# A change to a kernel

A Trainium2 kernel in raw Bass. Each change is traced through the code before it is run; then its result is given, and at the end why.

## The inputs

The reference program's inputs, by name, type and shape:

~~~text
x: float32 [1250, 512]
src: int32 [40000]
dst: int32 [40000]
edge_attr_128: float32 [40000, 128]
edge_weight: float32 [40000]
L0_gnn_wc: float32 [512, 512]
L0_gnn_wn: float32 [512, 512]
L0_gnn_bias: float32 [512]
L1_gnn_Wq: float32 [2, 512, 512]
L1_gnn_bq: float32 [2, 512]
L1_gnn_Wk: float32 [2, 512, 512]
L1_gnn_Wv: float32 [2, 512, 512]
L1_gnn_Wo: float32 [2, 512, 512]
L1_gnn_bo: float32 [2, 512]
L1_gnn_W1: float32 [2, 256, 512]
L1_gnn_b1: float32 [2, 256]
L1_gnn_W2: float32 [2, 512, 256]
L1_gnn_b2: float32 [2, 512]
L1_gnn_g1: float32 [2, 512]
L1_gnn_beta1: float32 [2, 512]
L1_gnn_g2: float32 [2, 512]
L1_gnn_beta2: float32 [2, 512]
L1_gnn_ln_g: float32 [512]
L1_gnn_ln_b: float32 [512]
L2_gnn_W: float32 [512, 512]
L2_gnn_b: float32 [512]
L3_gnn_W_edge: float32 [128, 512]
L3_gnn_b_edge: float32 [512]
L3_gnn_eps: float32 []
L3_gnn_W1: float32 [512, 1024]
L3_gnn_b1: float32 [1024]
L3_gnn_g1: float32 [1024]
L3_gnn_be1: float32 [1024]
L3_gnn_W2: float32 [1024, 512]
L3_gnn_b2: float32 [512]
L3_gnn_g2: float32 [512]
L3_gnn_be2: float32 [512]
L3_gnn_gA: float32 [512]
L3_gnn_bA: float32 [512]
L3_gnn_M1: float32 [512, 1024]
L3_gnn_M2: float32 [1024, 512]
L3_gnn_gB: float32 [512]
L3_gnn_bB: float32 [512]
~~~

## The kernel

This version passes the check below. Parts that the changes do not touch are left out, as marked.

~~~python
import concourse.bass as bass
from concourse import mybir
F32 = mybir.dt.float32
F32R = mybir.dt.float32r
F16 = mybir.dt.float16
BF16 = mybir.dt.bfloat16
I32 = mybir.dt.int32
U32 = mybir.dt.uint32
U16 = mybir.dt.uint16
ALU = mybir.AluOpType
ACT = mybir.ActivationFunctionType
AX = mybir.AxisListType.X
P = 128
N = 1250
D = 512
E = 40000
NB = -(-N // P)
NP = NB * P
KC = D // P
# ... lines 20 to 22 left out
GT = 4
GE = GT * P
REC = 4
C3 = 417
# ... lines 27 to 35 left out
DH = D // H
# ... lines 37 to 39 left out
ED = 128
D2 = 2 * D
EPS = 1e-5
ARENA, ARENA_END = 16512, 229344
# ... lines 44 to 51 left out
    def then(self, ins):
        self.eng.wait_ge(self.sem, self.mark(ins))
class Region:
    def __init__(self, nc, start, end):
        self.nc, self.at, self.end = nc, start, end
    def take(self, name, shape, dt):
        size = {F32: 4, F32R: 4, I32: 4, U32: 4, F16: 2, BF16: 2, U16: 2}[dt]
        for n in shape[1:]:
            size *= n
        t = self.nc.alloc_sbuf_tensor_at(name, shape, dt, offset=self.at)
        self.at += -(-size // 32) * 32
        assert self.at <= self.end, (name, self.at, self.end)
        return t
class Norm:
    PIECES = 3
    def __init__(self, nc, r, name, n):
        self.n = n
        self.pieces = r.take(name + "_pieces", [P, n, self.PIECES, 6], F32)
        self.mean_var = r.take(name + "_mean_var", [P, n, 2], F32)
        self.var, self.dev = r.take(name + "_var", [P, n], F32), r.take(name + "_dev", [P, n], F32)
    def stats(self, dve, me, b, *rows):
        for j, piece in enumerate(rows):
# ... lines 74 to 84 stand in the diff
    def apply(self, dve, b, rows):
        return dve.tensor_scalar(rows, rows, self.mean_var[:, b, 0:1], self.dev[:, b:b + 1], ALU.subtract, ALU.mult)
def gate(eng, sem, value, passed):
    eng.wait_ge(sem, value)
    eng.sem_inc(passed, 1)
def last_rows(b):
    return min(P, N - b * P)
def row_of(vector):
    return vector.rearrange("(o n) -> o n", o=1).to_broadcast([P, vector.shape[0]])
def constants(nc, k):
    made = nc.alloc_semaphore("const_made")
    with nc.Block() as block:
        @block.gpsimd
        def _(pool):
            pool.memset(k.ident[:], 0.0).then_inc(made, 1)
# ... lines 100 to 102 left out
            pool.affine_select(out=k.ident[:], in_=k.ident[:], compare_op=ALU.not_equal, fill=1.0,
# ... lines 104 to 117 left out
            pool.tensor_copy(k.ident16[:], k.ident[:]).then_inc(made, 1)
            pool.tensor_scalar(k.pad_rows[:], k.pad_rows[:], float(last_rows(NB - 1)), 1.0, ALU.is_ge, ALU.mult).then_inc(made, 1)
# ... lines 120 to 141 left out
def sort_edges(nc, k, a):
    S = nc.alloc_semaphore
# ... lines 144 to 146 left out
    x_loaded, w_loaded, x_transposed, xt_copied = S("x_loaded"), S("w0_loaded"), S("x_transposed"), S("xt_copied")
    dense_done, dense_copied, id_made = S("dense0_done"), S("beta_copied"), S("id_made")
    alpha_done, bias_loaded = S("alpha_done"), S("bias0_loaded")
# ... lines 150 to 167 left out
    bias = r.take("bias0", [P, D], F32)
    ps_off, ps_tot, ps_d = k.bank[:, 4, :], k.bank[:, 5, :], k.bank
    with nc.Block() as block:
        T, OFF, TOT, GRP, GS, M = range(6)
        @block.sync
        def _(sp):
# ... lines 174 to 180 left out
            sp.dma_start(wc[:], a.L0_gnn_wc.rearrange("(c p) n -> p c n", p=P)).then_inc(w_loaded, 16)
            sp.dma_start(wn[:], a.L0_gnn_wn.rearrange("(c p) n -> p c n", p=P)).then_inc(w_loaded, 16)
            sp.dma_start(bias[:], row_of(a.L0_gnn_bias)).then_inc(bias_loaded, 16)
# ... lines 184 to 195 left out
        def _(pool):
            pool.iota(k.rec[:, :, 3], pattern=[[1, EC]], base=0, channel_multiplier=EC,
                      allow_small_or_imprecise_dtypes=True).then_inc(id_made, 1)
            pool.wait_ge(id_made, 1)
            pool.wait_ge(pos_ready, 1)
            scatter_edges(pool, S, "scatter3", pos3, k.rec, stage, k.slots3_dram, P * NT3, scattered, prefilled)
        @block.vector
        def _(dve):
            me = Steps(nc, dve, "sort_dve")
            def place(bucket, nk, tiles, turn, to):
                def row(j):
# ... lines 207 to 214 left out
                dve.tensor_copy(row(T), counts[:, :, EC - 1]).then_inc(totals_ready, 1)
                dve.wait_ge(offsets_ready, 2 * turn)
# ... lines 217 to 267 left out
            dve.wait_ge(bias_loaded, 16)
            for b in range(NB):
                dve.wait_ge(dense_done, 2 * b + 1)
                me.then(dve.tensor_tensor(k.alpha[:, b, :], ps_d[:, 2 * b % 4, :], k.alpha[:, b, :], ALU.add))
                dve.tensor_tensor(k.alpha[:, b, :], k.alpha[:, b, :], bias[:], ALU.add).then_inc(alpha_done, 1)
# ... lines 273 to 290 left out
        def _(pe):
            def offsets(turn, nk):
                pe.wait_ge(totals_ready, turn)
# ... lines 294 to 303 left out
            pe.wait_ge(w_loaded, 32)
# ... lines 305 to 314 left out
        def _(act):
            for b in range(NB):
                act.wait_ge(x_transposed, b + 1)
                act.copy(xt[:, :, b * P:(b + 1) * P], ps_d[:, b % 4, :].rearrange("p (c n) -> p c n", c=KC)).then_inc(xt_copied, 1)
            for b in range(NB):
                act.wait_ge(dense_done, 2 * b + 2)
                act.copy(k.beta[:, b, :], ps_d[:, (2 * b + 1) % 4, :]).then_inc(dense_copied, 1)
def edge_matrices(nc, k):
    S = nc.alloc_semaphore
    acc_cleared, hots_built, chunk_done, added = S("acc_cleared"), S("hots_built"), S("chunk_done"), S("chunk_added")
# ... lines 325 to 332 left out
    with nc.Block() as block:
        @block.gpsimd
        def _(pool):
            pool.memset(acc_a, 0.0).then_inc(acc_cleared, 1)
            scatter_edges(pool, S, "scatter1", k.pos, k.rec, stage, k.slots_dram, P * NT, scattered, k.prefilled1)
        @block.sync
        def _(sp):
            for u in range(2):
                sp.wait_ge(scattered[u], 8 * EC)
            sp.dma_start(slots[:].rearrange("p t w -> p (t w)"), k.slots_dram.rearrange("(p t) w -> p (t w)", p=P)).then_inc(slots_back, 16)
            sp.wait_ge(slots_back, 16)
        @block.vector
        def _(dve):
# ... lines 346 to 356 left out
            def add(g, u):
                to = dve.value_load(k.place3[0:1, bass.ds(g, 1)], min_val=0, max_val=(NB - 1) * NP + 2 * C3)
                dve.wait_ge(added, g * 2 + 4)
                for c, acc in enumerate((acc_c, acc_a)):
                    dve.wait_ge(chunk_done, g * 2 + c + 5)
                    rows = acc[:, bass.ds(to, C3)]
# ... lines 363 to 378 left out
        def _(act):
            with act.Fori(0, NG3 // 2) as i:
                for u in range(2):
                    g = i * 2 + u
                    act.wait_ge(chunk_done, g * 2 + 2)
                    for j in range(GT):
                        act.wait_ge(hots_built, g * (GT + 1) + j + 1)
                        for q in (1, 2) if j < 2 else (0, 1, 2):
                            last = act.activation(hot_dst[:, u, j, 1 + q, :], hot_dst[:, u, j, 0, :], ACT.Copy,
                                                  scale=k.slot_w[:, q, bass.ds(g * GT + j, 1)])
# ... lines 389 to 405 left out
def transpose_weights_of_edges(nc, k):
    S = nc.alloc_semaphore
    transposed, copied, stored, summed = S("at_transposed"), S("at_copied"), S("at_stored"), S("deg_summed")
    r = Region(nc, k.acc_end, ARENA_END)
    rows = r.take("at_rows", [P, 2, NP], F32)
    with nc.Block() as block:
        @block.tensor
        def _(pe):
            for s in range(NB):
                if s >= 2:
                    pe.wait_ge(copied, s - 1)
                for b in range(NB):
                    t = pe.transpose(k.bank[:, 4 * (s % 2) + b // 4, b % 4 * P:(b % 4 + 1) * P], k.acc_a[:, b, s * P:(s + 1) * P], k.ident[:])
                t.then_inc(transposed, 1)
        @block.scalar
        def _(act):
            for s in range(NB):
                act.wait_ge(transposed, s + 1)
                if s >= 2:
                    act.wait_ge(stored, 16 * (s - 1))
                act.copy(rows[:, s % 2, 0:2 * 512].rearrange("p (b n) -> p b n", n=512), k.bank[:, 4 * (s % 2):4 * (s % 2) + 2, :])
                act.copy(rows[:, s % 2, 2 * 512:NP], k.bank[:, 4 * (s % 2) + 2, 0:NP - 2 * 512]).then_inc(copied, 1)
        @block.sync
        def _(sp):
            for s in range(NB):
                sp.wait_ge(copied, s + 1)
                sp.dma_start(k.at_dram[s * P:(s + 1) * P, :], rows[:, s % 2, :]).then_inc(stored, 16)
                sp.wait_ge(stored, 16 * (s + 1))
        @block.vector
        def _(dve):
            dve.tensor_reduce(k.deg[:], k.acc_a[:], axis=AX, op=ALU.add).then_inc(summed, 1)
            dve.wait_ge(summed, 1)
def layer0(nc, k):
    S = nc.alloc_semaphore
    ct_transposed, ct_copied, gamma_done, y_done = S("ct_transposed"), S("ct_copied"), S("gamma_done"), S("y0_done")
    inv_ready, var_ready, dev_ready, x1_ready, x1_stored = S("inv0_ready"), S("var0_ready"), S("dev0_ready"), S("x1_ready"), S("x1_stored")
# ... lines 442 to 444 left out
    norm = Norm(nc, r, "norm0", NB)
# ... lines 446 to 470 left out
        def _(act):
            for s in range(NB):
                act.wait_ge(ct_transposed, s + 1)
                act.copy(k.ct[:, s, 0:2 * 512].rearrange("p (b n) -> p b n", n=512), k.bank[:, 3 * (s % 2):3 * (s % 2) + 2, :])
                act.copy(k.ct[:, s, 2 * 512:NP], k.bank[:, 3 * (s % 2) + 2, 0:NP - 2 * 512]).then_inc(ct_copied, 1)
            act.wait_ge(var_ready, 1)
            act.sqrt(norm.dev[:], norm.var[:]).then_inc(dev_ready, 1)
            for b in range(NB):
                act.wait_ge(x1t_done, b + 1)
                act.copy(k.x1t[:, :, b * P:(b + 1) * P], k.bank[:, b % 4, :].rearrange("p (c n) -> p c n", c=KC)).then_inc(x1t_copied, 1)
# ... lines 481 to 503 left out
        def _(sp):
            for b in range(NB):
                sp.wait_ge(x1_ready, b + 1)
                sp.dma_start(k.x1_dram[b * P:(b + 1) * P, :], y[:, b, :]).then_inc(x1_stored, 16)
            sp.wait_ge(x1_stored, 16 * NB)
WIDE = (0, C3, 2 * C3)
# ... lines 510 to 514 left out
    S = at.sem
    w_loaded, w_turned, w_copied = [S(f"wqkv_loaded{j}") for j in range(3)], S("wqkv_turned"), S("wqkv_copied")
# ... lines 517 to 548 left out
            def turn(j):
                pe.wait_ge(w_loaded[j], 16)
                for c in range(KC):
                    n = j * KC + c
                    if n >= 2:
                        pe.wait_ge(w_copied, n - 1)
                    turned(pe, k, n % 2, w_rows[:, j % 2], c, KC).then_inc(w_turned, 1)
# ... lines 556 to 626 left out
    plan = [("max", 0, b) for b in range(NB)] + [("turn", 0)]
# ... lines 628 to 639 left out
    S = nc.alloc_semaphore
# ... lines 641 to 643 left out
    rows = r.take("feature_rows", [P, 2, GT * ED], F32)
    parts = r.take("feature_parts", [P, 2, 2, GT * ED], F32R)
    share = NG // LAYERS
    before = l * share
# ... lines 648 to 654 left out
    def split(i, u, first=False):
# ... lines 656 to 681 left out
    S = at.sem
# ... lines 683 to 695 left out
    raw = r.take("raw", [P, W3], F32)
    inv = r.take("inv_s", [P, PIECE], F32)
    plan = score_plan()
    turns, bank_of = [], {}
    for item in plan:
# ... lines 701 to 705 left out
        def _(pool):
            gather_edge_features(nc, pool, r, k, a, l)
        @block.sync
        def _(sp):
            for h in range(H):
                u, p = h % 2, h // 2
                rows = slice(DH * u, DH * (u + 1))
                if h >= 2:
                    sp.wait_ge(st_done, 3 * NB * (h - 1))
                for j, (to, kind) in enumerate(((keys[0:DH, u, :], 2), (keys[DH:P, u, :], 3),
                                                (queries[0:DH, u, :], 0), (queries[DH:P, u, :], 0),
                                                (keys_more[0:DH, u, :], 2), (queries_more[0:DH, u, :], 1))):
                    sp.dma_start(to.bitcast(F32), k.qk_dram[kind, p, rows, :]).then_inc(loaded[u][j], 16)
# ... lines 719 to 737 left out
            def turn(h):
                pe.wait_ge(max_ready, h + 1)
                for i in range(2):
                    to = k.bank[0:3, next_bank("turn"), :].bitcast(BF16)
                    for b in range(5):
                        t = pe.transpose(to[:, b * P:(b + 1) * P], parts[:, 5 * i + b, :], k.ident16[:])
                    t.then_inc(max_turned, 1)
# ... lines 745 to 823 left out
                    dve.tensor_copy(queries_more[DH:DH + 3, h % 2, i * 5 * P:(i + 1) * 5 * P], k.bank[0:3, bank_of["turn", h, i], :].bitcast(BF16)[:, 0:5 * P]).then_inc(max_copied, 1)
# ... lines 825 to 854 left out
def finish_layer(nc, k, a, l, at):
    S = at.sem
    w_loaded, w_turned, w_copied = [S(f"wo12_loaded{j}") for j in range(3)], S("wo12_turned"), S("wo12_copied")
    o_done, o_added, f_done, f_added, h_done, h_copied = S("o_done"), S("o_added"), S("f_done"), S("f_added"), S("h_done"), S("h_copied")
    var_ready, dev_ready, x_ready = S("bn_var_ready"), S("bn_dev_ready"), S("bn_x_ready")
    r = Region(nc, at.temps, k.tail - 4 * KC * NP)
    rows = r.take("wo12_rows", [P, KC, D], F32)
# ... lines 862 to 864 left out
    norm = Norm(nc, r, "bn", KC)
    scale, shift = r.take("bn_scale", [P, KC], F32), r.take("bn_shift", [P, KC], F32)
    hid = r.take("hidden", [P, FF // P, NP], F32)
    FP = FF // P
    turns = [(0, c, KC, wo[:, c, :]) for c in range(KC)] + [(1, c, FP, w1[:, c, :]) for c in range(KC)] + [(2, c, KC, w2[:, c, :]) for c in range(FP)]
    with nc.Block() as block:
        @block.sync
        def _(sp):
            for j, (w, n, m) in enumerate(((a.L1_gnn_Wo, KC, D), (a.L1_gnn_W1, FP, D), (a.L1_gnn_W2, KC, FF))):
                if j:
                    sp.wait_ge(w_turned, 4 * j)
                sp.dma_start(rows[:, 0:n, 0:m], w[bass.ds(l, 1), :, :].rearrange("l (o p) i -> p (l o) i", p=P)).then_inc(w_loaded[j], 16)
        @block.tensor
        def _(pe):
# ... lines 879 to 886 left out
            def product(w, x, inputs, outputs, done, free):
# ... lines 888 to 904 left out
        def _(act):
# ... lines 906 to 910 left out
            for n in range(3 * FP):
                act.wait_ge(h_done, n + 1)
                c = WIDE[n % 3]
                act.activation(hid[:, n // 3, c:c + C3], k.bank[:, 2 + n % 4, 0:C3], ACT.Relu,
                               bias=at.vec[:, at.B1 + n // 3:at.B1 + n // 3 + 1]).then_inc(h_copied, 1)
# ... lines 916 to 940 left out
def layer1(nc, k, a):
    at = Names()
    at.sems = []
    def sem(name):
        at.sems.append(nc.alloc_semaphore(name))
        return at.sems[-1]
    at.sem = sem
    at.BO, at.G1, at.BETA1, at.B1, at.B2, at.G2, at.BETA2, at.NV = 4, 8, 12, 16, 18, 22, 26, 30
    r = Region(nc, k.shared_end, k.tail - 4 * KC * NP)
    at.agg = r.take("agg_t", [P, HP, NP], F32)
    at.val = r.take("val", [P, NB, HP, 3 * DH], F32)
    at.vec_rows = r.take("vec_rows", [at.NV, P], F32)
    at.vec = r.take("vec", [P, at.NV], F32)
    at.bq = r.take("bq8", [P, KC], F32)
    at.temps = r.at
# ... lines 956 to 961 left out
            def _(pool):
                for s in at.sems:
                    pool.sem_clear(s)
def layer2(nc, k, a):
    S = nc.alloc_semaphore
    turned_back, z_copied, x1_loaded, rows_loaded, w_loaded, at_loaded = (
        S("l1_turned_back"), S("z_copied"), S("x1_loaded"), [S(f"rows2_loaded{j}") for j in range(4)], S("w2_loaded"), S("at_loaded"))
    var_ready, dev_ready, x2_ready, x2t_done, x2t_copied = S("l2_var_ready"), S("l2_dev_ready"), S("x2_ready"), S("x2t_done"), S("x2t_copied")
# ... lines 970 to 979 left out
    gain, shift, bias, b_edge = (r.take(n, [P, D], F32) for n in ("ln_g_row", "ln_b_row", "l2_b_row", "b_edge_row"))
    dinv, has, root = r.take("dinv", [P, NB], F32), r.take("has_deg", [P, NB], F32), r.take("deg_dev", [P, NB], F32)
    norms = [Norm(nc, r, f"norm2{j}", NB) for j in range(3)]
    x = k.x3
    weights = Region(nc, k.tail, ARENA_END).take("at", [P, NB, NP], F32)
    with nc.Block() as block:
        @block.sync
        def _(sp):
            sp.dma_start(x[:], k.x1_dram.rearrange("(b p) f -> p b f", p=P)).then_inc(x1_loaded, 16)
            for j, (row, v) in enumerate(((shift, a.L1_gnn_ln_b), (gain, a.L1_gnn_ln_g), (bias, a.L2_gnn_b), (b_edge, a.L3_gnn_b_edge))):
                sp.dma_start(row[:], row_of(v)).then_inc(rows_loaded[j], 16)
            sp.dma_start(w[:], a.L2_gnn_W.rearrange("(c p) n -> p c n", p=P)).then_inc(w_loaded, 16)
            sp.dma_start(weights[:], k.at_dram.rearrange("(b p) n -> p b n", p=P)).then_inc(at_loaded, 16)
            for b in range(NB):
                sp.wait_ge(table_ready, b + 1)
                sp.dma_start(k.table_dram[b * P:(b + 1) * P, :], z[:, b, :]).then_inc(table_stored, 16)
            sp.wait_ge(table_stored, 16 * NB)
# ... lines 997 to 1042 left out
        def _(act):
            for b in range(NB):
                act.wait_ge(turned_back, b + 1)
                act.copy(z[:, b, :], k.bank[:, b % 4, :]).then_inc(z_copied, 1)
            act.wait_ge(deg_ready, 1)
            act.sqrt(root[:], root[:]).then_inc(deg_root, 1)
            for j in range(2):
                act.wait_ge(var_ready, j + 1)
                act.sqrt(norms[j].dev[:], norms[j].var[:]).then_inc(dev_ready, 1)
            for b in range(NB):
                act.wait_ge(x2t_done, b + 1)
                act.copy(xt[:, :, b * P:(b + 1) * P], k.bank[:, b % 4, :].rearrange("p (c n) -> p c n", c=KC)).then_inc(x2t_copied, 1)
            act.wait_ge(var_ready, 3)
            act.sqrt(norms[2].dev[:], norms[2].var[:]).then_inc(dev_ready, 1)
        @block.vector
        def _(dve):
# ... lines 1059 to 1069 left out
            dve.wait_ge(dev_ready, 1)
            norms[0].invert(dve, me)
            dve.wait_ge(rows_loaded[1], 16)
# ... lines 1073 to 1077 left out
            dve.wait_ge(dev_ready, 2)
            norms[1].invert(dve, me)
            for b in range(NB):
                norms[1].apply(dve, b, z[:, b, :]).then_inc(x2_ready, 1)
            for b in range(NB):
                dve.wait_ge(h_done, b + 1)
                dve.tensor_scalar(h[:, b, :], k.bank[:, 4 + b % 2, :], dinv[:, b:b + 1], None, ALU.mult).then_inc(h_scaled, 1)
# ... lines 1085 to 1093 left out
            dve.wait_ge(dev_ready, 3)
            norms[2].invert(dve, me)
            for b in range(NB):
                norms[2].apply(dve, b, x[:, b, :]).then_inc(x3_ready, 1)
WHOLE = (0,)
SPLIT = [j for j in range(GT) if j not in WHOLE]
def edge_messages(nc, k, a):
    S = nc.alloc_semaphore
    w_loaded, staged, got_x, got_e = S("we_loaded"), S("idx_staged"), [S(f"got_x{u}") for u in range(2)], [S(f"got_e{u}") for u in range(2)]
# ... lines 1103 to 1115 left out
    w_high, w_low = r.take("w_edge_high", [ED, D], F32R), r.take("w_edge_low", [ED, D], F32R)
    ident_r = r.take("ident_r", [P, P], F32R)
    agg = k.agg[:].rearrange("p b f -> p (b f)")
    features = k.features_dram.rearrange("l p n -> (l p) n")
    with nc.Block() as block:
        @block.sync
        def _(sp):
# ... lines 1123 to 1125 left out
            sp.dma_start(we[:], a.L3_gnn_W_edge).then_inc(w_loaded, 16)
# ... lines 1127 to 1144 left out
        def _(pe):
            def turn(i, u):
                pe.wait_ge(got_e[u], i * 16 + 16)
                for q in range(2):
                    for j in range(GT):
                        t = pe.matmul(k.bank[:, q, j * P:(j + 1) * P], ea[:, u, q, j, :], ident_r[:], start=True, stop=True)
                    t.then_inc(turned_e, 1)
            def embed(i, u):
                g = i * 2 + u
                pe.wait_ge(e_copied, g * 2 + 2)
                for j in range(GT):
                    pe.wait_ge(added_x, g * GT + GT + j + 1)
                    to, at = k.bank[:, 2 + j, :], slice(j * P, (j + 1) * P)
                    pe.matmul(to, et[:, u, 0, at], w_high[:], start=True, stop=False)
                    pe.matmul(to, et[:, u, 0, at], w_low[:], start=False, stop=False)
                    pe.matmul(to, et[:, u, 1, at], w_high[:], start=False, stop=True).then_inc(emb_done, 1)
# ... lines 1161 to 1188 left out
        def _(act):
            def copy_turned(i, u, first=False):
# ... lines 1191 to 1193 left out
                for q in range(2):
                    act.wait_ge(turned_e, g * 2 + q + 1)
                    act.copy(et[:, u, q, :], k.bank[:, q, :]).then_inc(e_copied, 1)
            def relu(i, u, first=False):
# ... lines 1198 to 1200 left out
                for j in range(GT):
                    act.wait_ge(added_x, g * GT + 2 * GT + j + 1)
                    to = whole[:, u, WHOLE.index(j), :] if j in WHOLE else high[:, u, SPLIT.index(j), :]
                    act.activation(to, msg[:, j, :], ACT.Relu).then_inc(relu_done, 1)
# ... lines 1205 to 1218 left out
        def _(dve):
            def lower(g, u, j):
                if j in WHOLE:
                    return
                dve.wait_ge(relu_done, g * GT + j + 1)
                dve.scalar_tensor_tensor(low[:, u, SPLIT.index(j), :], msg[:, j, :], 0.0, high[:, u, SPLIT.index(j), :].bitcast(F32), ALU.max, ALU.subtract).then_inc(low_done, 1)
            def add_x(i, u, first=False):
                g = i * 2 + u
                dve.wait_ge(got_x[u], i * (16 * GT) + 16 * GT)
                for j in range(GT):
# ... lines 1229 to 1234 left out
                    if j >= 2:
                        lower(g, u, j - 2)
                    elif not first:
                        lower(g - 1, 1 - u, j + 2)
# ... lines 1239 to 1242 left out
            def add_sum(i, u):
                g = i * 2 + u
                to = dve.value_load(k.blk[0:1, bass.ds(g, 1)], min_val=0, max_val=NB - 1) * D
                dve.wait_ge(summed, g + 1)
                dve.wait_ge(agg_added, g + 2)
                rows = agg[:, bass.ds(to, D)]
                dve.tensor_tensor(rows, k.bank[:, 6 + u, :], rows, ALU.add).then_inc(agg_added, 1)
            dve.sem_inc(added_x, 2 * GT)
            dve.memset(agg, 0.0).then_inc(agg_added, 2)
            dve.tensor_copy(ident_r[:], k.ident[:]).then_inc(w_split, 1)
            dve.wait_ge(w_loaded, 16)
            dve.tensor_copy(w_high[:], we[:]).then_inc(w_split, 1)
            dve.wait_ge(w_split, 2)
            dve.tensor_tensor(w_low[:], we[:], w_high[:].bitcast(F32), ALU.subtract).then_inc(w_split, 1)
# ... lines 1257 to 1261 left out
                add_sum(i, 0)
                one_hot(i + 1, 0)
                add_x(i + 1, 0)
                add_sum(i, 1)
                one_hot(i + 1, 1)
                add_x(i + 1, 1)
            lower(NG - 1, 1, GT - 2)
# ... lines 1269 to 1367 stand in the diff
        matrix, vectors = a.L3_gnn_W2, (a.L3_gnn_b2, a.L3_gnn_g2, a.L3_gnn_be2, a.L3_gnn_gA, a.L3_gnn_bA)
# ... lines 1369 to 1375 stand in the diff
                for b in range(NB):
                    sp.wait_ge(result, b + 1)
                    n = last_rows(b)
                    sp.dma_start(out[b * P:b * P + n, :], y[0:n, b, :]).then_inc(stored, 16)
# ... lines 1380 to 1472 stand in the diff
    k = Names()
    k.slots_dram = nc.dram_tensor("slots_dram", (P * NT, REC), F32).ap()
    k.slots3_dram = nc.dram_tensor("slots3_dram", (P * NT3, REC), F32).ap()
    k.at_dram = nc.dram_tensor("at_dram", (NP, NP), F32).ap()
    k.table_dram = nc.dram_tensor("table_dram", (NP, D), F32).ap()
    k.qk_dram = nc.dram_tensor("qk_dram", (4, HP, P, NP), F32).ap()
    k.features_dram = nc.dram_tensor("features_dram", (LAYERS, NG // LAYERS * P, 2 * GT * ED), F32).ap()
    k.x1_dram = nc.dram_tensor("x1_dram", (NP, D), F32).ap()
    k.bank = nc.alloc_psum_tensor("bank", [P, 8, 512], F32)
    r = Region(nc, ARENA, ARENA_END)
    k.ident = r.take("ident", [P, P], F32)
    k.before = r.take("before", [P, P], F32)
# ... lines 1485 to 1498 left out
    k.alpha = r.take("alpha", [P, NB, D], F32)
    k.beta = r.take("beta", [P, NB, D], F32)
# ... lines 1501 to 1509 left out
    k.tail = ARENA_END - 2 * 2 * NB * NP
    r = Region(nc, k.tail, ARENA_END)
# ... lines 1512 to 1520 left out
    layer1(nc, k, a)
    nc.clear_and_free_semaphores(nc.allocated_since(used))
    nc.all_engine_barrier()
    r = Region(nc, k.shared_end, ARENA_END)
    k.x3 = r.take("x3", [P, NB, D], F32)
    k.x3_end = r.at
    layer2(nc, k, a)
# ... lines 1528 to 1535 stand in the diff
    return k
_INS = ["x", "src", "dst", "edge_attr_128", "edge_weight", "L0_gnn_wc", "L0_gnn_wn", "L0_gnn_bias",
        "L1_gnn_Wq", "L1_gnn_bq", "L1_gnn_Wk", "L1_gnn_Wv", "L1_gnn_Wo", "L1_gnn_bo", "L1_gnn_W1", "L1_gnn_b1",
        "L1_gnn_W2", "L1_gnn_b2", "L1_gnn_g1", "L1_gnn_beta1", "L1_gnn_g2", "L1_gnn_beta2", "L1_gnn_ln_g", "L1_gnn_ln_b",
        "L2_gnn_W", "L2_gnn_b", "L3_gnn_W_edge", "L3_gnn_b_edge", "L3_gnn_eps", "L3_gnn_W1", "L3_gnn_b1", "L3_gnn_g1",
        "L3_gnn_be1", "L3_gnn_W2", "L3_gnn_b2", "L3_gnn_g2", "L3_gnn_be2", "L3_gnn_gA", "L3_gnn_bA", "L3_gnn_M1", "L3_gnn_M2",
        "L3_gnn_gB", "L3_gnn_bB"]
def kernel(**inputs):
# ... lines 1544 to 1553 left out
    out = nc.dram_tensor("out_0", (N, D), F32, kind="ExternalOutput").ap()
    program(nc, a, out)
    return run_bass_kernel_spmd(nc, [arrays], core_ids=[0]).results[0]["out_0"]
~~~

## The check

Each version is built for the chip and then run in the instruction-level simulator with its race detector on. The run must end, and the outputs must be finite and agree with the reference within bounds. A version can fail by a data race, a semaphore race, a deadlock, NaN or inf, wrong values, a read of memory that it has not written, or a refusal by the build. The simulator fills memory that was never written with NaN and refuses most reads of bytes that still belong to an earlier tile.

## Change 1, to the kernel above

~~~diff
--- before.py
+++ after.py
@@ -74,11 +74,11 @@
             me.mark(dve.bn_stats(self.pieces[:, b, j, :], piece))
         dve.wait_ge(me.sem, me.n)
         me.mark(dve.bn_aggr(self.mean_var[:, b, :], self.pieces[:, b, 0:len(rows), :]))
-    def variance(self, dve, me, ready):
+    def variance(self, dve, me, ready, first=0, end=None):
         dve.wait_ge(me.sem, me.n)
-        dve.tensor_scalar(self.var[:], self.mean_var[:, :, 1], EPS, None, ALU.add).then_inc(ready, 1)
-    def invert(self, dve, me):
-        me.then(dve.reciprocal(self.dev[:], self.dev[:]))
+        dve.tensor_scalar(self.var[:, first:end], self.mean_var[:, first:end, 1], EPS, None, ALU.add).then_inc(ready, 1)
+    def invert(self, dve, me, first=0, end=None):
+        me.then(dve.reciprocal(self.dev[:, first:end], self.dev[:, first:end]))
     def affine(self, dve, me, b, rows, gain, shift):
         me.then(dve.scalar_tensor_tensor(rows, rows, self.mean_var[:, b, 0:1], gain, ALU.subtract, ALU.mult))
         return dve.scalar_tensor_tensor(rows, rows, self.dev[:, b:b + 1], shift, ALU.mult, ALU.add)
@@ -1269,99 +1269,156 @@
             lower(NG - 1, 1, GT - 1)
             add_sum(NG // 2 - 1, 0)
             add_sum(NG // 2 - 1, 1)
+BATCHES = ((0, 4), (4, 8), (8, NB))
+def exact(pe, to, left, right, chunks):
+    for n, c in enumerate(chunks):
+        pe.matmul(to, left(0, c), right(0, c), start=(n == 0), stop=False)
+        pe.matmul(to, left(0, c), right(1, c), start=False, stop=False)
+        m = pe.matmul(to, left(1, c), right(0, c), start=False, stop=(n == len(chunks) - 1))
+    return m
 def widen(nc, k, a):
     S = nc.alloc_semaphore
-    eps_loaded, w_loaded, rows_loaded = S("eps_loaded"), S("w31_loaded"), S("rows31_loaded")
-    h_ready, h_turned, h_copied, wide_done, wide_added = S("h3_ready"), S("h3_turned"), S("h3_copied"), S("wide_done"), S("wide_added")
-    var_ready, dev_ready, scaled, gelu_done, g_turned, g_copied = (
-        S("wide_var_ready"), S("wide_dev_ready"), S("wide_scaled"), S("wide_gelu"), S("wide_turned"), S("wide_copied"))
-    r = Region(nc, k.agg_end, ARENA_END)
-    k.wide_t = r.take("wide_t", [P, 2 * KC, NP], F32)
+    eps_loaded, bias_loaded, vec_loaded = S("eps_loaded"), S("bias31_loaded"), S("vec31_loaded")
+    w_loaded, w_high, w_low = [S(f"w31_loaded{c}") for c in range(KC)], S("w31_high"), S("w31_low")
+    h_ready, h_turned, h_high, h_low = S("h3_ready"), S("h3_turned"), S("h3_high"), S("h3_low")
+    vec_turned, vec_copied, wide_done, wide_added = S("vec31_turned"), S("vec31_copied"), S("wide_done"), S("wide_added")
+    var_ready, dev_ready, scaled, turned_z, gelu_high, gelu_low = (
+        S("wide_var_ready"), S("wide_dev_ready"), S("wide_scaled"), S("wide_turned"), S("wide_gelu_high"), S("wide_gelu_low"))
+    r = Region(nc, k.wide_end, ARENA_END)
     wide = r.take("wide", [P, NB, D2], F32)
-    w = r.take("w31", [P, KC, D2], F32)
-    bias, gain, shift = (r.take(n, [P, D2], F32) for n in ("b31_row", "g31_row", "be31_row"))
-    ht = k.wide_t[:, 0:KC, :]
+    w = r.take("w31", [P, 2, KC, D2], F32R)
+    bias = r.take("b31_row", [P, D2], F32)
+    vec_rows, vec = r.take("vec31_rows", [4 * KC, P], F32), r.take("vec31", [P, 4 * KC], F32)
     one_eps = r.take("one_eps", [P, 1], F32)
     norm = Norm(nc, r, "norm31", NB)
+    raw = Region(nc, k.wide_end, ARENA_END).take("w31_raw", [P, KC, D2], F32)
+    gelu = Region(nc, k.x3_end, k.agg_end).take("gelu31", [P, 2, 512], F32)
     h = k.agg
+    plan = [("product", b) for b in range(NB)]
+    for n, (_, end) in enumerate(BATCHES):
+        for half in range(2):
+            at = min(end + 1 + half, NB) + 2 * KC * n + KC * half
+            plan[at:at] = [("turn", n, c) for c in range(KC * half, KC * half + KC)]
+    turns = [item[1:] for item in plan if item[0] == "turn"]
     with nc.Block() as block:
         @block.sync
         def _(sp):
             sp.dma_start(one_eps[:], row_of(a.L3_gnn_eps)).then_inc(eps_loaded, 16)
-            sp.dma_start(w[:], a.L3_gnn_W1.rearrange("(c p) n -> p c n", p=P)).then_inc(w_loaded, 16)
-            for row, v in ((bias, a.L3_gnn_b1), (gain, a.L3_gnn_g1), (shift, a.L3_gnn_be1)):
-                sp.dma_start(row[:], row_of(v)).then_inc(rows_loaded, 16)
+            for c in range(KC):
+                sp.dma_start(raw[:, c, :], a.L3_gnn_W1[c * P:(c + 1) * P, :]).then_inc(w_loaded[c], 16)
+            sp.dma_start(bias[:], row_of(a.L3_gnn_b1)).then_inc(bias_loaded, 16)
+            for j, v in enumerate((a.L3_gnn_g1, a.L3_gnn_be1)):
+                sp.dma_start(vec_rows[2 * KC * j:2 * KC * (j + 1), :], v.rearrange("(c p) -> c p", p=P)).then_inc(vec_loaded, 16)
+        @block.gpsimd
+        def _(pool):
+            for c in range(KC):
+                pool.wait_ge(w_high, c + 1)
+                pool.tensor_tensor(w[:, 1, c, :], raw[:, c, :], w[:, 0, c, :].bitcast(F32), ALU.subtract).then_inc(w_low, 1)
         @block.tensor
         def _(pe):
+            pe.wait_ge(vec_loaded, 32)
+            pe.transpose(k.bank[:, 7, 0:4 * KC], vec_rows[:], k.ident[0:4 * KC, 0:4 * KC]).then_inc(vec_turned, 1)
             for b in range(NB):
                 pe.wait_ge(h_ready, b + 1)
-                if b >= 2:
-                    pe.wait_ge(h_copied, b - 1)
+                if b >= 4:
+                    pe.wait_ge(h_low, b - 3)
                 for c in range(KC):
-                    t = pe.transpose(k.bank[:, b % 2, c * P:(c + 1) * P], h[:, b, c * P:(c + 1) * P], k.ident[:])
+                    t = pe.transpose(k.bank[:, b % 4, c * P:(c + 1) * P], h[:, b, c * P:(c + 1) * P], k.ident[:])
                 t.then_inc(h_turned, 1)
-            pe.wait_ge(w_loaded, 16)
-            for b in range(NB):
-                pe.wait_ge(h_copied, b + 1)
-                if b >= 2:
-                    pe.wait_ge(wide_added, b - 1)
-                for o in range(2):
-                    for c in range(KC):
-                        m = pe.matmul(k.bank[:, 4 + 2 * (b % 2) + o, :], ht[:, c, b * P:(b + 1) * P], w[:, c, o * D:(o + 1) * D],
-                                      start=(c == 0), stop=(c == KC - 1))
-                m.then_inc(wide_done, 1)
-            for b in range(NB):
-                pe.wait_ge(gelu_done, b + 1)
-                if b >= 2:
-                    pe.wait_ge(g_copied, b - 1)
-                for c in range(2 * KC):
-                    t = pe.transpose(k.bank[:, 2 * (b % 2) + c // 4, c % 4 * P:(c % 4 + 1) * P], wide[:, b, c * P:(c + 1) * P], k.ident[:])
-                t.then_inc(g_turned, 1)
+            pe.wait_ge(h_low, NB)
+            pe.wait_ge(w_low, KC)
+            pe.wait_ge(vec_copied, 1)
+            n = 0
+            for item in plan:
+                if item[0] == "product":
+                    b = item[1]
+                    if b >= 2:
+                        pe.wait_ge(wide_added, b - 1)
+                    for o in range(2):
+                        m = exact(pe, k.bank[:, 4 + 2 * (b % 2) + o, :], lambda q, c: k.wide_t[:, b, q, c, :],
+                                  lambda q, c: w[:, q, c, o * D:(o + 1) * D], range(KC))
+                    m.then_inc(wide_done, 1)
+                else:
+                    first, end = BATCHES[item[1]]
+                    pe.wait_ge(scaled, end)
+                    if n >= 4:
+                        pe.wait_ge(gelu_high, n - 3)
+                    for b in range(first, end):
+                        t = pe.transpose(k.bank[:, n % 4, (b - first) * P:(b - first + 1) * P], wide[:, b, item[2] * P:(item[2] + 1) * P], k.ident[:])
+                    t.then_inc(turned_z, 1)
+                    n += 1
         @block.scalar
         def _(act):
             for b in range(NB):
+                if b < KC:
+                    act.wait_ge(w_loaded[b], 16)
+                    act.copy(w[:, 0, b, :], raw[:, b, :]).then_inc(w_high, 1)
                 act.wait_ge(h_turned, b + 1)
-                act.copy(ht[:, :, b * P:(b + 1) * P], k.bank[:, b % 2, :].rearrange("p (c n) -> p c n", c=KC)).then_inc(h_copied, 1)
-            act.wait_ge(var_ready, 1)
-            act.sqrt(norm.dev[:], norm.var[:]).then_inc(dev_ready, 1)
-            for b in range(NB + 1):
-                if b < NB:
-                    act.wait_ge(scaled, b + 1)
-                    act.activation(wide[:, b, :], wide[:, b, :], ACT.Gelu).then_inc(gelu_done, 1)
-                if b:
-                    act.wait_ge(g_turned, b)
-                    act.copy(k.wide_t[:, :, (b - 1) * P:b * P], k.bank[:, 2 * ((b - 1) % 2):2 * ((b - 1) % 2) + 2, :]
-                             .rearrange("p o (c n) -> p (o c) n", c=KC)).then_inc(g_copied, 1)
+                act.copy(k.wide_t[:, b, 0, 0:KC, :], k.bank[:, b % 4, :].rearrange("p (c n) -> p c n", c=KC)).then_inc(h_high, 1)
+            for n, (batch, c) in enumerate(turns):
+                first, end = BATCHES[batch]
+                if c == 0:
+                    act.wait_ge(var_ready, batch + 1)
+                    act.sqrt(norm.dev[:, first:end], norm.var[:, first:end]).then_inc(dev_ready, 1)
+                act.wait_ge(turned_z, n + 1)
+                if n >= 2:
+                    act.wait_ge(gelu_low, n - 1)
+                wide_of = (end - first) * P
+                act.activation(gelu[:, n % 2, 0:wide_of], k.bank[:, n % 4, 0:wide_of], ACT.Gelu, bias=vec[:, 2 * KC + c:2 * KC + c + 1], scale=vec[:, c:c + 1])
+                act.activation(k.wide_t[:, first:end, 0, c, :], k.bank[:, n % 4, 0:wide_of].rearrange("p (b n) -> p b n", n=P), ACT.Gelu,
+                               bias=vec[:, 2 * KC + c:2 * KC + c + 1], scale=vec[:, c:c + 1]).then_inc(gelu_high, 1)
         @block.vector
         def _(dve):
             me = Steps(nc, dve, "widen_dve")
+            dve.wait_ge(vec_turned, 1)
+            dve.tensor_copy(vec[:], k.bank[:, 7, 0:4 * KC]).then_inc(vec_copied, 1)
             dve.wait_ge(eps_loaded, 16)
             me.then(dve.tensor_scalar(one_eps[:], one_eps[:], 1.0, None, ALU.add))
-            for b in range(NB):
-                dve.scalar_tensor_tensor(h[:, b, :], k.x3[:, b, :], one_eps[:], h[:, b, :], ALU.mult, ALU.add).then_inc(h_ready, 1)
-            dve.wait_ge(rows_loaded, 48)
-            for b in range(NB):
+            for b in range(NB + 1):
+                if b < NB:
+                    dve.scalar_tensor_tensor(h[:, b, :], k.x3[:, b, :], one_eps[:], h[:, b, :], ALU.mult, ALU.add).then_inc(h_ready, 1)
+                if b:
+                    dve.wait_ge(h_high, b)
+                    dve.tensor_tensor(k.wide_t[:, b - 1, 1, 0:KC, :], k.bank[:, (b - 1) % 4, :].rearrange("p (c n) -> p c n", c=KC),
+                                      k.wide_t[:, b - 1, 0, 0:KC, :].bitcast(F32), ALU.subtract).then_inc(h_low, 1)
+            dve.wait_ge(bias_loaded, 16)
+            def lower(n):
+                batch, c = turns[n]
+                first, end = BATCHES[batch]
+                dve.wait_ge(gelu_high, n + 1)
+                dve.tensor_tensor(k.wide_t[:, first:end, 1, c, :], gelu[:, n % 2, 0:(end - first) * P].rearrange("p (b n) -> p b n", n=P),
+                                  k.wide_t[:, first:end, 0, c, :].bitcast(F32), ALU.subtract).then_inc(gelu_low, 1)
+            n = 0
+            for item in plan:
+                if item[0] == "turn":
+                    lower(n)
+                    n += 1
+                    continue
+                b = item[1]
                 dve.wait_ge(wide_done, b + 1)
                 dve.tensor_tensor(wide[:, b, :].rearrange("p (o n) -> p o n", o=2), k.bank[:, 4 + 2 * (b % 2):6 + 2 * (b % 2), :],
                                   bias[:].rearrange("p (o n) -> p o n", o=2), ALU.add).then_inc(wide_added, 1)
                 dve.wait_ge(wide_added, b + 1)
                 norm.stats(dve, me, b, wide[:, b, 0:D], wide[:, b, D:D2])
-            norm.variance(dve, me, var_ready)
-            dve.wait_ge(dev_ready, 1)
-            norm.invert(dve, me)
-            for b in range(NB):
-                norm.affine(dve, me, b, wide[:, b, :], gain[:], shift[:]).then_inc(scaled, 1)
-            dve.wait_ge(scaled, NB)
+                for batch, (first, end) in enumerate(BATCHES):
+                    if b == end - 1:
+                        norm.variance(dve, me, var_ready, first, end)
+                        dve.wait_ge(dev_ready, batch + 1)
+                        norm.invert(dve, me, first, end)
+                        for j in range(first, end):
+                            norm.apply(dve, j, wide[:, j, :]).then_inc(scaled, 1)
 def narrow(nc, k, a, second, out):
     S, which = nc.alloc_semaphore, "ab"[second]
-    w_loaded, rows_loaded, done, added = S("w32_loaded" + which), S("rows32_loaded" + which), S("narrow_done" + which), S("narrow_added" + which)
+    w_loaded, w_high, w_low = [S(f"w32_loaded{j}" + which) for j in range(KC)], S("w32_high" + which), S("w32_low" + which)
+    rows_loaded, done, added = S("rows32_loaded" + which), S("narrow_done" + which), S("narrow_added" + which)
     var_ready, dev_ready, scaled, gelu_done = S("n_var_ready" + which), S("n_dev_ready" + which), S("n_scaled" + which), S("n_gelu" + which)
     result, stored = S("n_result" + which), S("out_stored" + which)
     r = Region(nc, k.wide_end, ARENA_END)
-    w = r.take("w32" + which, [P, 2 * KC, D], F32)
     y = r.take("y32" + which, [P, NB, D], F32)
+    w = r.take("w32" + which, [P, 2, 2 * KC, D], F32R)
     rows = [r.take(f"row32{which}{j}", [P, D], F32) for j in range(5)]
     norms = [Norm(nc, r, f"norm32{which}{j}", NB) for j in range(2)]
+    raw = Region(nc, k.wide_end, ARENA_END).take("w32_raw" + which, [P, 2 * KC, D], F32)
     if second:
         matrix, vectors = a.L3_gnn_M2, (a.L3_gnn_gB, a.L3_gnn_bB)
     else:
@@ -1369,7 +1426,8 @@
     with nc.Block() as block:
         @block.sync
         def _(sp):
-            sp.dma_start(w[:], matrix.rearrange("(c p) n -> p c n", p=P)).then_inc(w_loaded, 16)
+            for j in range(KC):
+                sp.dma_start(raw[:, 2 * j:2 * j + 2, :], matrix[2 * j * P:2 * (j + 1) * P, :].rearrange("(c p) n -> p c n", p=P)).then_inc(w_loaded[j], 16)
             for row, v in zip(rows, vectors):
                 sp.dma_start(row[:], row_of(v)).then_inc(rows_loaded, 16)
             if second:
@@ -1380,93 +1438,139 @@
                 sp.wait_ge(stored, 16 * NB)
         @block.tensor
         def _(pe):
-            pe.wait_ge(w_loaded, 16)
-            for b in range(NB):
-                if b >= 4:
-                    pe.wait_ge(added, b - 3)
-                for c in range(2 * KC):
-                    m = pe.matmul(k.bank[:, b % 4, :], k.wide_t[:, c, b * P:(b + 1) * P], w[:, c, :], start=(c == 0), stop=(c == 2 * KC - 1))
-                m.then_inc(done, 1)
+            pe.wait_ge(w_low, KC)
+            for b in range(NB):
+                if b >= 8:
+                    pe.wait_ge(added, b - 7)
+                exact(pe, k.bank[:, b % 8, :], lambda q, c: k.wide_t[:, b, q, c, :], lambda q, c: w[:, q, c, :], range(2 * KC)).then_inc(done, 1)
         @block.scalar
         def _(act):
-            act.wait_ge(var_ready, 1)
-            act.sqrt(norms[0].dev[:], norms[0].var[:]).then_inc(dev_ready, 1)
-            if not second:
-                for b in range(NB):
-                    act.wait_ge(scaled, b + 1)
-                    act.activation(y[:, b, :], y[:, b, :], ACT.Gelu).then_inc(gelu_done, 1)
-            act.wait_ge(var_ready, 2)
-            act.sqrt(norms[1].dev[:], norms[1].var[:]).then_inc(dev_ready, 1)
+            for j in range(KC):
+                act.wait_ge(w_loaded[j], 16)
+                act.copy(w[:, 0, 2 * j:2 * j + 2, :], raw[:, 2 * j:2 * j + 2, :]).then_inc(w_high, 1)
+            for n, (first, end) in enumerate(BATCHES):
+                act.wait_ge(var_ready, 2 * n + 1)
+                act.sqrt(norms[0].dev[:, first:end], norms[0].var[:, first:end]).then_inc(dev_ready, 1)
+                if not second:
+                    for b in range(first, end):
+                        act.wait_ge(scaled, b + 1)
+                        act.activation(y[:, b, :], y[:, b, :], ACT.Gelu).then_inc(gelu_done, 1)
+                act.wait_ge(var_ready, 2 * n + 2)
+                act.sqrt(norms[1].dev[:, first:end], norms[1].var[:, first:end]).then_inc(dev_ready, 1)
         @block.vector
         def _(dve):
             me = Steps(nc, dve, "narrow_dve" + which)
+            for j in range(KC):
+                dve.wait_ge(w_high, j + 1)
+                dve.tensor_tensor(w[:, 1, 2 * j:2 * j + 2, :], raw[:, 2 * j:2 * j + 2, :], w[:, 0, 2 * j:2 * j + 2, :].bitcast(F32), ALU.subtract).then_inc(w_low, 1)
             dve.wait_ge(rows_loaded, 16 * len(vectors))
-            for b in range(NB):
-                dve.wait_ge(done, b + 1)
-                other = k.agg[:, b, :] if second else rows[0][:]
-                dve.tensor_tensor(y[:, b, :], k.bank[:, b % 4, :], other, ALU.add).then_inc(added, 1)
-                dve.wait_ge(added, b + 1)
-                norms[0].stats(dve, me, b, y[:, b, :])
-            norms[0].variance(dve, me, var_ready)
-            dve.wait_ge(dev_ready, 1)
-            norms[0].invert(dve, me)
             gain, shift = (rows[0], rows[1]) if second else (rows[1], rows[2])
-            for b in range(NB):
-                norms[0].affine(dve, me, b, y[:, b, :], gain[:], shift[:]).then_inc(scaled, 1)
-            for b in range(NB):
-                if second:
-                    dve.wait_ge(scaled, b + 1)
-                else:
-                    dve.wait_ge(gelu_done, b + 1)
-                me.then(dve.tensor_tensor(y[:, b, :], y[:, b, :], k.x3[:, b, :], ALU.add))
-                norms[1].stats(dve, me, b, y[:, b, :])
-            norms[1].variance(dve, me, var_ready)
-            dve.wait_ge(dev_ready, 2)
-            norms[1].invert(dve, me)
-            for b in range(NB):
-                if second:
-                    norms[1].apply(dve, b, y[:, b, :]).then_inc(result, 1)
-                else:
-                    me.then(dve.scalar_tensor_tensor(k.agg[:, b, :], y[:, b, :], norms[1].mean_var[:, b, 0:1], rows[3][:], ALU.subtract, ALU.mult))
-                    dve.scalar_tensor_tensor(k.agg[:, b, :], k.agg[:, b, :], norms[1].dev[:, b:b + 1], rows[4][:], ALU.mult, ALU.add).then_inc(result, 1)
+            for n, (first, end) in enumerate(BATCHES):
+                for b in range(first, end):
+                    dve.wait_ge(done, b + 1)
+                    other = k.agg[:, b, :] if second else rows[0][:]
+                    dve.tensor_tensor(y[:, b, :], k.bank[:, b % 8, :], other, ALU.add).then_inc(added, 1)
+                    dve.wait_ge(added, b + 1)
+                    norms[0].stats(dve, me, b, y[:, b, :])
+                norms[0].variance(dve, me, var_ready, first, end)
+                dve.wait_ge(dev_ready, 2 * n + 1)
+                norms[0].invert(dve, me, first, end)
+                for b in range(first, end):
+                    norms[0].affine(dve, me, b, y[:, b, :], gain[:], shift[:]).then_inc(scaled, 1)
+                for b in range(first, end):
+                    if second:
+                        dve.wait_ge(scaled, b + 1)
+                    else:
+                        dve.wait_ge(gelu_done, b + 1)
+                    me.then(dve.tensor_tensor(y[:, b, :], y[:, b, :], k.x3[:, b, :], ALU.add))
+                    norms[1].stats(dve, me, b, y[:, b, :])
+                norms[1].variance(dve, me, var_ready, first, end)
+                dve.wait_ge(dev_ready, 2 * n + 2)
+                norms[1].invert(dve, me, first, end)
+                for b in range(first, end):
+                    if second:
+                        norms[1].apply(dve, b, y[:, b, :]).then_inc(result, 1)
+                    else:
+                        me.then(dve.scalar_tensor_tensor(k.agg[:, b, :], y[:, b, :], norms[1].mean_var[:, b, 0:1], rows[3][:], ALU.subtract, ALU.mult))
+                        dve.scalar_tensor_tensor(k.agg[:, b, :], k.agg[:, b, :], norms[1].dev[:, b:b + 1], rows[4][:], ALU.mult, ALU.add).then_inc(result, 1)
             dve.wait_ge(result, NB)
 def widen_again(nc, k, a):
     S = nc.alloc_semaphore
-    w_loaded, h_turned, h_copied, done, gelu_done = S("m1_loaded"), S("ha_turned"), S("ha_copied"), S("m_done"), S("m_gelu")
+    w_loaded, w_high, w_low = [S(f"m1_loaded{c}") for c in range(KC)], S("m1_high"), S("m1_low")
+    h_turned, h_high, h_low, done, gelu_high, gelu_low = S("ha_turned"), S("ha_high"), S("ha_low"), S("m_done"), S("m_gelu_high"), S("m_gelu_low")
     r = Region(nc, k.wide_end, ARENA_END)
-    w = r.take("m1_w", [P, KC, D2], F32)
-    ht = r.take("ha_t", [P, KC, NP], F32)
+    ht = r.take("ha_t", [P, NB, 2, KC, P], F32R)
+    w = r.take("m1_w", [P, 2, KC, D2], F32R)
+    gelu = r.take("m_gelu", [P, 2, 512], F32)
+    raw_at = k.wide_end + 4 * 2 * KC * P * (NB - 4)
+    raw = Region(nc, raw_at, ARENA_END).take("m1_raw", [P, KC, D2], F32)
+    pieces = [(batch, o) for batch in range(len(BATCHES)) for o in range(2 * KC)]
     with nc.Block() as block:
         @block.sync
         def _(sp):
-            sp.dma_start(w[:], a.L3_gnn_M1.rearrange("(c p) n -> p c n", p=P)).then_inc(w_loaded, 16)
+            for c in range(KC):
+                sp.dma_start(raw[:, c, :], a.L3_gnn_M1[c * P:(c + 1) * P, :]).then_inc(w_loaded[c], 16)
         @block.tensor
         def _(pe):
-            for b in range(NB):
+            def turn(b):
                 if b >= 2:
-                    pe.wait_ge(h_copied, b - 1)
+                    pe.wait_ge(h_low, b - 1)
                 for c in range(KC):
                     t = pe.transpose(k.bank[:, b % 2, c * P:(c + 1) * P], k.agg[:, b, c * P:(c + 1) * P], k.ident[:])
                 t.then_inc(h_turned, 1)
-            pe.wait_ge(w_loaded, 16)
-            pe.wait_ge(h_copied, NB)
-            for n in range(2 * KC * 3):
-                o, c = n // 3, WIDE[n % 3]
+            for b in range(NB - 4):
+                turn(b)
+            pe.wait_ge(w_low, KC)
+            for n, (batch, o) in enumerate(pieces):
+                first, end = BATCHES[batch]
+                if (batch, o) == (0, 1):
+                    for b in range(NB - 4, NB):
+                        turn(b)
+                pe.wait_ge(h_low, end)
                 if n >= 6:
-                    pe.wait_ge(gelu_done, n - 5)
-                for i in range(KC):
-                    m = pe.matmul(k.bank[:, 2 + n % 6, 0:C3], w[:, i, o * P:(o + 1) * P], ht[:, i, c:c + C3], start=(i == 0), stop=(i == KC - 1))
-                m.then_inc(done, 1)
+                    pe.wait_ge(gelu_high, n - 5)
+                exact(pe, k.bank[:, 2 + n % 6, 0:(end - first) * P], lambda q, c: w[:, q, c, o * P:(o + 1) * P],
+                      lambda q, c: ht[:, first:end, q, c, :], range(KC)).then_inc(done, 1)
         @block.scalar
         def _(act):
-            for b in range(NB):
+            def high_part(b):
                 act.wait_ge(h_turned, b + 1)
-                act.copy(ht[:, :, b * P:(b + 1) * P], k.bank[:, b % 2, :].rearrange("p (c n) -> p c n", c=KC)).then_inc(h_copied, 1)
-            for n in range(2 * KC * 3):
-                o, c = n // 3, WIDE[n % 3]
+                act.copy(ht[:, b, 0, :, :], k.bank[:, b % 2, :].rearrange("p (c n) -> p c n", c=KC)).then_inc(h_high, 1)
+            for b in range(NB - 4):
+                high_part(b)
+            for c in range(KC):
+                act.wait_ge(w_loaded[c], 16)
+                act.copy(w[:, 0, c, :], raw[:, c, :]).then_inc(w_high, 1)
+            act.wait_ge(w_low, KC)
+            for b in range(NB - 4, NB):
+                high_part(b)
+            for n, (batch, o) in enumerate(pieces):
+                first, end = BATCHES[batch]
                 act.wait_ge(done, n + 1)
-                act.activation(k.wide_t[:, o, c:c + C3], k.bank[:, 2 + n % 6, 0:C3], ACT.Gelu).then_inc(gelu_done, 1)
-            act.wait_ge(gelu_done, 2 * KC * 3)
+                if n >= 2:
+                    act.wait_ge(gelu_low, n - 1)
+                from_bank = k.bank[:, 2 + n % 6, 0:(end - first) * P]
+                act.activation(gelu[:, n % 2, 0:(end - first) * P], from_bank, ACT.Gelu)
+                act.activation(k.wide_t[:, first:end, 0, o, :], from_bank.rearrange("p (b n) -> p b n", n=P), ACT.Gelu).then_inc(gelu_high, 1)
+        @block.vector
+        def _(dve):
+            def low_part(b):
+                dve.wait_ge(h_high, b + 1)
+                dve.tensor_tensor(ht[:, b, 1, :, :], k.bank[:, b % 2, :].rearrange("p (c n) -> p c n", c=KC), ht[:, b, 0, :, :].bitcast(F32),
+                                  ALU.subtract).then_inc(h_low, 1)
+            for b in range(NB - 4):
+                low_part(b)
+            for c in range(KC):
+                dve.wait_ge(w_high, c + 1)
+                dve.tensor_tensor(w[:, 1, c, :], raw[:, c, :], w[:, 0, c, :].bitcast(F32), ALU.subtract).then_inc(w_low, 1)
+            for b in range(NB - 4, NB):
+                low_part(b)
+            for n, (batch, o) in enumerate(pieces):
+                first, end = BATCHES[batch]
+                dve.wait_ge(gelu_high, n + 1)
+                dve.tensor_tensor(k.wide_t[:, first:end, 1, o, :], gelu[:, n % 2, 0:(end - first) * P].rearrange("p (b n) -> p b n", n=P),
+                                  k.wide_t[:, first:end, 0, o, :].bitcast(F32), ALU.subtract).then_inc(gelu_low, 1)
+            dve.wait_ge(gelu_low, len(pieces))
 class Names:
     pass
 def program(nc, a, out):
@@ -1528,8 +1632,9 @@
     k.agg = r.take("agg", [P, NB, D], F32)
     k.agg_end = r.at
     edge_messages(nc, k, a)
+    k.wide_t = r.take("wide_t", [P, NB, 2, 2 * KC, P], F32R)
+    k.wide_end = r.at
     widen(nc, k, a)
-    k.wide_end = k.agg_end + 4 * 2 * KC * NP
     narrow(nc, k, a, False, None)
     widen_again(nc, k, a)
     narrow(nc, k, a, True, out)
~~~

### Trace

1. The diff, hunk by hunk.
 - `Norm.variance` and `Norm.invert` take `first, end` and slice `var`, `mean_var` and `dev`.
 - `BATCHES` and `exact` are new: three F32R products per chunk.
 - `widen` is rewritten. It has a split `w`, a split `k.wide_t`, `vec` in place of the gain and shift rows, `raw` over `wide`, `gelu` over `k.agg`, banks 0-3, 4-7 and 7, and a `plan` list driving PE and DVE, with `turns` driving ACT.
 - `narrow` gets a split `w`, `raw` over `y`, eight banks, and batches on `var_ready`/`dev_ready`.
 - `widen_again` gets a split `ht` and `w`, `raw` over the tail of `ht`, and `pieces` over banks 2-7.
 - `program` takes `k.wide_t` from `r` after `edge_messages`.

2. Constants: NB = 10, KC = 4, `BATCHES` = (0,4), (4,8), (8,10). The slices `first:end` match `mean_var[:, first:end, 1]`. The defaults keep the other callers whole.

3. Space. `x3` and `agg` take 20480 bytes each, and `wide_t` takes 10·2·8·128·4 = 81920. In `widen`, `wide` is 40960, `w` is 32768, `bias` is 4096, and the rest is 512+128+32+736+96+64+64 = 1632. That is 202336 above `k.shared_end`, whose value comes from lines left out. No total can be formed.

4. Do the overlays in `widen` hold? `raw` is 16384 bytes over `wide` blocks 0-3. The first write of `wide[:, 0, :]` waits on `wide_done` 1, which follows `pe.wait_ge(w_low, KC)`. Each `w_low` follows a Pool read of `raw`, itself behind `w_high`, so both readers are finished. `gelu` covers `agg` blocks 0 and 1. ACT first writes it after `turned_z`, which PE signals after `pe.wait_ge(h_low, NB)`, so the transposes of `h` are past. Later `narrow` writes `k.agg` before its second call reads it. These overlays close.

5. Can ACT read `vec` before DVE has copied it? ACT has no wait on `vec_copied`. PE does have `pe.wait_ge(vec_copied, 1)`, before every `turned_z`, and ACT waits `turned_z` before each activation that reads `vec`. The order is transitive. The transpose gives 16 columns: gain at `vec[:, c]`, shift at `vec[:, 8 + c]`. Bank 7 is rewritten by product 1, also after `vec_copied`.

6. Phase of `h`: PE for b = 4 waits `h_low` 1. DVE emits low 0 in its iteration 1, after `h_high` 1. ACT's copy b waits `h_turned` b+1, which needs `h_ready` b+1. At b = 9, PE waits `h_low` 6, given in DVE's iteration 6. DVE and ACT read one bank in turn, since low waits on high. This phase ends.

7. The `plan` list, by hand. It starts as p0..p9.
 - n = 0, half 0: `at` = min(5,10)+0+0 = 5, so t0-t3 go behind p4.
 - n = 0, half 1: `at` = min(6,10)+0+4 = 10. p5 sits at index 9, so t4-t7 go behind p5.
 - Now p6, p7, p8, p9 are at 14, 15, 16, 17.
 - n = 1, half 0: `at` = 9+8+0 = 17, so t8-t11 go between p8 and p9. p9 moves to 21.
 - n = 1, half 1: `at` = 10+8+4 = 22, so t12-t15 go behind p9.
 - n = 2: `at` = 10+16 = 26 and then 30, so t16-t23 go at the end.

 The order is p0-p4, t0-t3, p5, t4-t7, p6, p7, p8, t8-t11, p9, t12-t23.

8. Batch 0, first trip. DVE at p3 runs `norm.variance` (`var_ready` 1) and waits `dev_ready` 1. ACT at n = 0 has `c == 0`, waits `var_ready` 1 and performs the sqrt. DVE applies four blocks, so `scaled` is 4. PE has issued p4 and then waits `scaled` 4 for t0. ACT at n = 2 needs `gelu_low` 1, which DVE gives by `lower(0)` right behind p4. No cycle.

9. Batch 1, middle trip. DVE reaches p7 after `lower(4)`..`lower(7)`, so `gelu_low` is 8. ACT can therefore finish n = 7 (it needs `gelu_low` 6) and arrive at n = 8, where `c == 0`. There it waits `var_ready` 2, given by DVE at p7, and performs the sqrt that gives `dev_ready` 2. No cycle here either. The condition that made it work is that every turn before n = 8 stands before p7 in DVE's plan.

10. Batch 2, last trip: does that condition hold for p9? `b == end - 1` is 9 == 9, so DVE at p9 runs `norm.variance(...)`, raising `var_ready` to 3, then `dve.wait_ge(dev_ready, batch + 1)`, a wait for 3. DVE has by then run `lower(0)`..`lower(11)`, so `gelu_low` = 12. `lower(12)` stands behind p9 in the plan.

11. Who raises `dev_ready` to 3? The only increment is the sqrt inside `if c == 0`, reached at n = 0, 8 and 16. ACT must pass n = 12..15 first.
 - n = 12: `turned_z` 13 is available, as PE passed p9 and `scaled` is 8. `gelu_low` 11 holds.
 - n = 13: `gelu_low` 12 holds.
 - n = 14: `act.wait_ge(gelu_low, n - 1)` wants 13, but the value is 12. The 13th increment is `lower(12)`, behind DVE's wait in step 10.

 So ACT waits for DVE at `gelu_low` 13, and DVE waits for ACT at `dev_ready` 3. The Trainium skill's architecture page says each engine has its own instruction stream and they synchronize only through semaphores, so neither stream can step past its wait.

12. Could another instruction feed either semaphore? `gelu_low` is incremented only in `lower`, and `dev_ready` only at ACT's sqrt. PE holds nothing back: t14 needs `gelu_high` 11, which is present, and t16 waits `scaled` 10, a third engine stuck behind the same cycle. The cycle stands on every schedule.

13. Remaining places, briefly. In `narrow`, `raw` (16384 bytes) lies inside `y` (20480), first rewritten after `done`, hence after `w_low` 4. ACT's order (`var_ready` 2n+1, the Gelus, `var_ready` 2n+2) matches DVE's batch order. PE at b = 8 waits `added` 1, and DVE adds block 0 early.

14. In `widen_again`, one block of `ht` is 4096 bytes. `raw_at` is `wide_end` + 24576, so `raw` covers blocks 6-9. Their writers run after `w_low` 4 (ACT waits it, and DVE's low follows `h_high`). PE turns 6-9 after piece 0, and ACT handles them before its pieces, so piece 0 only waits in its bank. This closes.

15. Operand legality. F32R matmul operands are written through F32R tensors by ACT, DVE and Pool, and Pool touches only SBUF. Each DVE subtraction has one PSUM input. The three-dimensional `ht[:, first:end, q, c, :]` meets a flat output of equal count; whether the builder wants equal ranks is not shown by the printed lines.

16. Weighing. The certain fault is the cycle in `widen`: DVE at product 9 waits `dev_ready` 3 while ACT at turn 14 waits `gelu_low` 13. No race or unwritten read was found before it. Space and operand rank stay small unknowns. The forecast is a deadlock.

Verdict before the run: it deadlocks (chance of passing: 3 in 100).

### Result

The version deadlocked.

~~~text
DeadlockException: Deadlock detected!
simulate(): machine quiescent with 19 timeline(s) still parked — deadlock:
  core 0 I-10280: parked on SemWait { wait: SyncWait { sync_type: semaphore, id: 164, ant_name: Some("wide_scaled"), wait_mode: sem_ge_imm, wait_value: Some(10), wait_reg: None }, receive_overhead_ns: 12 }
  core 0 I-10401: parked on SemWait { wait: SyncWait { sync_type: semaphore, id: 167, ant_name: Some("wide_gelu_low"), wait_mode: sem_ge_imm, wait_value: Some(13), wait_reg: None }, receive_overhead_ns: 8 }
  core 0 I-10594: parked on SemWait { wait: SyncWait { sync_type: semaphore, id: 163, ant_name: Some("wide_dev_ready"), wait_mode: sem_ge_imm, wait_value: Some(3), wait_reg: None }, receive_overhead_ns: 7 }
[cut]
~~~

## Trying a fix

Step 11 names the cycle: ACT's `wide_gelu_low` 13 is turn 14, DVE's `wide_dev_ready` 3 is product 9. `wide_scaled` 10 is PE at turn 16, as in step 12; the rest is cut. The repair must place turns 12 to 15 before product 9.

~~~diff
--- before.py
+++ after.py
@@ -1298,5 +1298,5 @@
     for n, (_, end) in enumerate(BATCHES):
         for half in range(2):
-            at = min(end + 1 + half, NB) + 2 * KC * n + KC * half
+            at = min(end + 1 + half, NB - (end < NB)) + 2 * KC * n + KC * half
             plan[at:at] = [("turn", n, c) for c in range(KC * half, KC * half + KC)]
     turns = [item[1:] for item in plan if item[0] == "turn"]
~~~

The insertion points become 5, 10, 17, 21, 26 and 30. Product 9 moves to index 25, behind turns 12 to 15, so `gelu_low` reaches 16 before DVE waits for `dev_ready` 3. ACT can pass turn 15 and run the last `sqrt`. Turns 16 to 23 stay behind product 9. PE and DVE share the order, and batch 1 writes other `wide_t` blocks than product 9 reads. Space passed the build; a hidden race or numerical fault remains the risk. Chance of passing: 87 in 100.

The patched version passed the check.

The run confirms that no deadlock is left and that the outputs agree; the patched version was not run on a chip. The patch cures the fault. It gives up issuing product 9 between the two halves of batch 1's turns. The sentence "The repair must place turns 12 to 15 before product 9" is too strong: moving VectorE's wait for the third `dev_ready`, together with the `invert` and `apply` calls that rely on it, behind `lower(15)` also breaks the cycle.

## Why change 1 failed

The deciding rule comes from the code: each engine runs its stream in order, so two streams stall for good when each waits for an increment that stands behind the other's wait. Before the change, ScalarE's single sqrt stood ahead of the whole Gelu loop and no `gelu_low` existed. A chip would hang too (not run), because the Trainium skill's page on debugging hangs lists an unsatisfiable set of semaphore waits as a cause.

The trace in hindsight. The forecast of the trace was right, by the real cause. Step 11 decided it, with step 7's expansion of `plan` beneath it.

Step 3 is false in "512+128+32+736+96+64+64 = 1632": `vec` is `[P, 4 * KC]`, 64 bytes, so the sum is 1568 and the total 202272, not 202336.

Step 15 is false in "Each DVE subtraction has one PSUM input": `lower` subtracts from `gelu`, and the weight splits from `raw`, both in SBUF with no PSUM input. These are still legal.

The pass of the patched version settles the doubts on space and on operand rank, since it keeps those lines. Step 3 had to leave its total open because the value of `k.shared_end` is in lines left out.

To carry over. When a phase is split into batches and one list orders the work of several engines, trace each batch by itself, the last one included. For each cross-engine wait placed after an item, check that the other engine can reach the matching increment without any increment that stands later in the waiter's own stream.
